# Residual-input loads moved from the sync queue to the scalar queue, and layer-norm input prefetch on the sync queue issued earlier in later passes

A Trainium2 kernel in raw Bass for eight cores, reviewed for correctness before it was run.

## The reference

~~~python
import numpy as np
import jax
import jax.numpy as jnp
def _softmax(x, axis=-1):
    return jax.nn.softmax(x, axis=axis)
def _gelu(x):
    return jax.nn.gelu(x, approximate=True)
def _silu(x):
    return jax.nn.silu(x)
def _sigmoid(x):
    return jax.nn.sigmoid(x)
def _layernorm(x, axis=-1, eps=1e-5):
    m = jnp.mean(x, axis=axis, keepdims=True)
    v = jnp.var(x, axis=axis, keepdims=True)
    return (x - m) / jnp.sqrt(v + eps)
def _scatter_add(tgt, idx, src, axis=0):
    return tgt.at[idx].add(src)
def _segment_sum(src, seg, n):
    return jax.ops.segment_sum(src, seg, n)
kernel_name = 'mk_recurrent_d1_jaxref_2048_8c30a0'
def setup_inputs(seed: int = 0):
    np.random.seed(seed)
    _w = jnp.asarray
    def _L0_attn_setup():
        import jax, jax.numpy as jnp
        import numpy as np
        B, S, H, D = (2, 4096, 16, 128)
        HID = H * D
        C = 128
        EPS = 1e-06
        key = jax.random.key(seed)
        ks = jax.random.split(key, 9)
        sc = 0.02
        w = lambda k: jax.random.normal(k, (HID, HID), jnp.float32) * sc
        return {'x': jax.random.normal(ks[0], (B, S, HID), jnp.float32), 'Wq': w(ks[1]), 'bq': jnp.zeros((HID,), jnp.float32), 'Wk': w(ks[2]), 'bk': jnp.zeros((HID,), jnp.float32), 'Wv': w(ks[3]), 'bv': jnp.zeros((HID,), jnp.float32), 'Wo': w(ks[4]), 'bo': jnp.zeros((HID,), jnp.float32)}
    _L0_attn_in = _L0_attn_setup()
    def _L0_ffn_setup():
        import jax, jax.numpy as jnp
        import numpy as np
        EPS = 1e-05
        key = jax.random.key(seed)
        k1, k2 = jax.random.split(key)
        B, S, D_IN, D_OUT = (8, 2048, 2048, 2048)
        x = jax.random.normal(k1, (B, S, D_IN), dtype=jnp.float32)
        W = jax.random.normal(k2, (D_IN, D_OUT), dtype=jnp.float32)
        ln_w = jnp.ones((D_IN,), dtype=jnp.float32)
        ln_b = jnp.zeros((D_IN,), dtype=jnp.float32)
        return {'x': x, 'W': W, 'ln_w': ln_w, 'ln_b': ln_b}
    _L0_ffn_in = _L0_ffn_setup()
    _d = {
        "L0_attn_x": _L0_attn_in["x"],
        "L0_attn_Wq": _L0_attn_in["Wq"],
        "L0_attn_bq": _L0_attn_in["bq"],
        "L0_attn_Wk": _L0_attn_in["Wk"],
        "L0_attn_bk": _L0_attn_in["bk"],
        "L0_attn_Wv": _L0_attn_in["Wv"],
        "L0_attn_bv": _L0_attn_in["bv"],
        "L0_attn_Wo": _L0_attn_in["Wo"],
        "L0_attn_bo": _L0_attn_in["bo"],
        "L0_ffn_W": _L0_ffn_in["W"],
        "L0_ffn_ln_w": _L0_ffn_in["ln_w"],
        "L0_ffn_ln_b": _L0_ffn_in["ln_b"],
    }
    _x0 = _d["L0_attn_x"]
    _d["L0_attn_x"] = jax.random.normal(jax.random.fold_in(jax.random.key(seed), 1), (8, 4096, 2048), dtype=_x0.dtype)
    del _x0
    return _d
def reference(L0_attn_x, L0_attn_Wq, L0_attn_bq, L0_attn_Wk, L0_attn_bk, L0_attn_Wv, L0_attn_bv, L0_attn_Wo, L0_attn_bo, L0_ffn_W, L0_ffn_ln_w, L0_ffn_ln_b):
    def _L0_attn_ref(x, Wq, bq, Wk, bk, Wv, bv, Wo, bo):
        import jax, jax.numpy as jnp
        import numpy as np
        B, S, H, D = (2, 4096, 16, 128)
        HID = H * D
        C = 128
        EPS = 1e-06
        Bx, Sx, hid = x.shape
        NC = Sx // C
        q = (x @ Wq + bq).reshape(Bx, Sx, H, D)
        k = (x @ Wk + bk).reshape(Bx, Sx, H, D)
        v = (x @ Wv + bv).reshape(Bx, Sx, H, D)
        qf = jax.nn.elu(q) + 1.0
        kf = jax.nn.elu(k) + 1.0
        qf = qf.reshape(Bx, NC, C, H, D)
        kf = kf.reshape(Bx, NC, C, H, D)
        vc = v.reshape(Bx, NC, C, H, D)
        kv = jnp.einsum('bnchd,bnche->bnhde', kf, vc)
        kv_ex = jnp.cumsum(kv, axis=1) - kv
        ksum = kf.sum(axis=2)
        ksum_ex = jnp.cumsum(ksum, axis=1) - ksum
        inter = jnp.einsum('bnchd,bnhde->bnche', qf, kv_ex)
        z_inter = jnp.einsum('bnchd,bnhd->bnch', qf, ksum_ex)
        A = jnp.einsum('bnchd,bnkhd->bnhck', qf, kf)
        causal = jnp.tril(jnp.ones((C, C), dtype=bool))
        A = jnp.where(causal[None, None, None], A, 0.0)
        intra = jnp.einsum('bnhck,bnkhe->bnche', A, vc)
        z_intra = jnp.swapaxes(A.sum(-1), 2, 3)
        out = (inter + intra) / (z_inter + z_intra + EPS)[..., None]
        out = out.reshape(Bx, Sx, hid)
        return out @ Wo + bo
    def _L0_ffn_ref(x, W, ln_w, ln_b):
        import jax, jax.numpy as jnp
        import numpy as np
        EPS = 1e-05
        mean = jnp.mean(x, axis=-1, keepdims=True)
        var = jnp.mean(jnp.square(x - mean), axis=-1, keepdims=True)
        xn = (x - mean) * jax.lax.rsqrt(var + EPS) * ln_w + ln_b
        scale = jnp.mean(jnp.abs(W))
        Wq = jnp.clip(jnp.round(W / scale), -1.0, 1.0)
        Wq = jax.lax.stop_gradient(Wq - W) + W
        return jnp.einsum('bsi,io->bso', xn, Wq)
    x = L0_attn_x
    xn = _layernorm(x, axis=-1)
    s = _L0_attn_ref(xn, L0_attn_Wq, L0_attn_bq, L0_attn_Wk, L0_attn_bk, L0_attn_Wv, L0_attn_bv, L0_attn_Wo, L0_attn_bo)
    g = _silu(_L0_ffn_ref(xn, L0_ffn_W, L0_ffn_ln_w, L0_ffn_ln_b))
    x = x + s * g
    return x
~~~

## The kernel before

This version passed the check below.

Parts that the change does not touch are left out, as marked.

~~~python
import numpy as np
import ml_dtypes
from contextlib import ExitStack
import concourse.bass as bass
import concourse.mybir as mybir
from concourse.bass_utils import run_bass_kernel_spmd
F32 = mybir.dt.float32
BF16 = mybir.dt.bfloat16
AF = mybir.ActivationFunctionType
ALU = mybir.AluOpType
AX = mybir.AxisListType.X
S = 4096
D = 2048
H = 16
T = 1024
NP = S // T
NT = D // 128
MT = T // 128
EPS_LN = 1e-5
EPS_AT = 1e-6
N_CORES = 8
NG = 160
QK0 = 32
FO0 = 96
NCHUNK = 20
LAST_SLOT = 68
NB = 3
VP = 258
VM = H // 2 * VP
HC = 129
SCALE_SLOT = 18
def tern_slot(hb):
    return 21 + 2 * hb
TERN_AT = {tern_slot(hb): hb for hb in range(32)}
C_AT = {tern_slot(8 * n + 7) + 2: n for n in range(4)}
B_AT = {tern_slot(8 * n + 7) + 3: n for n in range(4)}
def abs_step(a):
    return 16 + 2 * a if a < 8 else QK0 + 2 * (a - 8) + 1
ABS_AT = {abs_step(a): a for a in range(16)}
def ln_step(p, m):
    return 122 + 4 * m if p == 0 else 108 + 6 * m
LN_AT = [{ln_step(p, m): (p + 1) * MT + m for m in range(MT)} if p + 1 < NP else {}
         for p in range(NP)]
def of_fo(i):
    n, m = divmod(i - FO0, 16)
    return n, m % 8, m >= 8
def turn_of_banks():
# ... lines 48 to 58 left out
TURN = turn_of_banks()
PLACE = {what: k for k, what in enumerate(TURN)}
# ... lines 61 to 64 left out
def slot_units(t):
    hh, r = divmod(t, 4)
    def head(h, s):
        return (h, s) if 0 <= h < H else None
    if r == 0:
        return head(hh - 2, 1), head(hh - 1, 0), None
# ... lines 71 to 75 left out
def build_nc():
    nc = bass.Bass("TRN2", target_bir_lowering=False, dynamic_dma_scratch_size=8192)
    x_in = nc.dram_tensor("x", [S, D], F32, kind="ExternalInput")
    y_out = nc.dram_tensor("y", [S, D], F32, kind="ExternalOutput")
    wv_in = nc.dram_tensor("w_v", [4, 128, 8192], F32, kind="ExternalInput")
    wqk_in = nc.dram_tensor("w_qk", [8, 128, 8192], F32, kind="ExternalInput")
    wo_in = nc.dram_tensor("w_o", [4, 128, 8192], F32, kind="ExternalInput")
    wf_in = nc.dram_tensor("w_f", [4, 128, 8192], F32, kind="ExternalInput")
    bq_in = nc.dram_tensor("b_q", [128, NT], F32, kind="ExternalInput")
    bk_in = nc.dram_tensor("b_k", [128, NT], F32, kind="ExternalInput")
    bv_in = nc.dram_tensor("b_v", [128, D], F32, kind="ExternalInput")
    bo_in = nc.dram_tensor("b_o", [128, D], F32, kind="ExternalInput")
    lnw_in = nc.dram_tensor("lnw", [128, NT], F32, kind="ExternalInput")
    lnb_in = nc.dram_tensor("lnb", [128, NT], F32, kind="ExternalInput")
    identb_in = nc.dram_tensor("identb", [128, 128], BF16, kind="ExternalInput")
    maskb_in = nc.dram_tensor("maskb", [128, 128], BF16, kind="ExternalInput")
    wscf = nc.dram_tensor("wscf", [4, 128, 8192], BF16, kind="Internal")
    with ExitStack() as ctx:
        e_ = ctx.enter_context
        def sb(name, shape, dt, cx=None):
            return (cx or ctx).enter_context(nc.sbuf_tensor(name, shape, dt))
# ... lines 97 to 100 left out
        brow = [sb(f"brow{i}", [128, 512], F32) for i in range(2)]
        xy = [sb(f"xy{i}", [128, 512], F32) for i in range(4)]
        identb = sb("identb_s", [128, 128], BF16)
        maskb = sb("maskb_s", [128, 128], BF16)
# ... lines 105 to 148 left out
        pj = [e_(nc.psum_tensor(f"pj{i}", [128, 512], F32)) for i in range(NB)]
        px = [e_(nc.psum_tensor(f"px{i}", [128, 512], F32)) for i in range(2)]
        pa = e_(nc.psum_tensor("pa", [128, 512], F32))
        po = e_(nc.psum_tensor("po", [128, 512], F32))
        pz = e_(nc.psum_tensor("pz", [128, 512], F32))
        pxt = [t.ap().bitcast(BF16) for t in px]
        ptr = pxt + [t.ap().bitcast(BF16) for t in (pa, po)]
        def sem(name):
            return e_(nc.semaphore(name))
# ... lines 158 to 161 left out
        s_xt = [sem(f"xt{i}") for i in range(2)]
        s_xr = [sem(f"xr{i}") for i in range(4)]
        s_ys = [sem(f"ys{i}") for i in range(4)]
        s_br = [sem(f"br{i}") for i in range(2)]
        s_ot = [sem(f"ot{i}") for i in range(4)]
# ... lines 167 to 177 left out
        s_aseq = sem("aseq")
        s_evq = sem("evq")
        s_silu = sem("silu")
        s_abs = sem("abs")
        s_wp = sem("wp")
        s_xc = sem("xc")
        s_c3 = sem("c3")
        s_cb = sem("cb")
        s_s0 = sem("s0")
        s_s13 = sem("s13")
        s_r = sem("r")
        s_r2 = sem("r2")
        s_vseq = sem("vseq")
        s_vini = sem("vini")
        s_lnb = sem("lnb")
        s_kq = sem("kq")
        s_vev = sem("vev")
        s_fev = sem("fev")
        s_oev = sem("oev")
        s_yd = sem("yd")
        s_kft = sem("kft")
        s_am = sem("am")
        s_ch = sem("ch")
        s_st = sem("st")
        s_nrm = sem("nrm")
        s_bn = sem("bn")
        s_xn = sem("xn")
        s_ter = sem("ter")
        s_wsum = sem("wsum")
        s_thr = sem("thr")
        INI_ALL = 5 * 16
        def xbuf(p):
            return big[(2 * p) % 3]
        def vbuf(p):
            return big[(2 * p + 1) % 3]
        def outs(p, h, s):
            return bass.AP(vbuf(p), s * 4 * VM + h * 128,
                           [[MT * VM, 128], [VM, 4], [1, 128]])
        def kv_out(u, j):
            if j < 3:
                return px[u % 2][:, j * HC:(j + 1) * HC]
            return pz[:, u % 2 * HC:(u % 2 + 1) * HC]
        def o_out(j):
            if j < 3:
                return po[:, j * HC:(j + 1) * HC]
            return pz[:, 2 * HC:3 * HC]
        def blocks(ap):
            return ap.rearrange("p (j c) -> p j c", c=128)
        block = e_(nc.Block())
        @block.sync
        def _(sync):
            def load_first(m):
                if m >= 4:
                    sync.wait_ge(s_xn, m - 3)
                sync.dma_start(out=xfirst[m % 4][:, :],
                               in_=x_in[m * 128:(m + 1) * 128, :]
                               ).then_inc(s_x[m % 4], 16)
            def load_x(g):
                if g % MT == 0:
                    sync.wait_ge(s_nrm, g // MT * 32)
                    for b in range(4):
                        sync.wait_ge(s_ot[b], 16 * 8 * (g // MT))
                sync.wait_ge(s_xn, g - 1)
                sync.dma_start(out=xln[g % 2][:, :],
                               in_=x_in[g * 128:(g + 1) * 128, :]
                               ).then_inc(s_x[g % 2], 16)
            def transpose_x(g):
                p, m = divmod(g, MT)
                if m == 0:
                    sync.wait_ge(s_mm, (p - 1) * NG)
                sync.wait_ge(s_xn, g + 1)
                sync.dma_start_transpose(
                    out=xbuf(p)[:, 0:NT * T].rearrange(
                        "p (i t) -> p i t", t=T)[:, :, m * 128:(m + 1) * 128],
                    in_=xn[g % 2][:, :]).then_inc(s_xt[g % 2], 16)
            def load_bias(p, e):
                k = p * 8 + e
                if 2 <= e < 6:
                    sync.wait_ge(s_vev, p * 32 + (e - 1) * 8)
                elif e >= 6:
                    sync.wait_ge(s_oev, p * 32 + (e - 5) * 8)
                elif p > 0:
                    sync.wait_ge(s_oev, (p - 1) * 32 + (e + 3) * 8)
                src = (bv_in, bo_in)[e // 4]
                n = e % 4
                sync.dma_start(
                    out=brow[k % 2][:, :],
                    in_=src[:, n * 512:(n + 1) * 512]
                    ).then_inc(s_br[k % 2], 16)
            def transpose_out(u, p, h, s):
                sync.wait_ge(s_nrm, u + 1)
                sync.dma_start_transpose(out=outs(p, h, s), in_=otok[u % 4][:, :]
                                         ).then_inc(s_ot[u % 4], 16)
            def load_piece(k):
                n, q = divmod(k % 16, 4)
                if k < 2:
                    sync.wait_ge(s_xn, MT)
                elif k < 18:
                    sync.wait_ge(s_abs, k - 1)
                else:
                    sync.wait_ge(s_wst[k % 2], 16 * ((k - 16) // 2))
                sync.dma_start(out=stg[k % 2][:, :],
                               in_=wf_in[n, :, q * D:(q + 1) * D]
                               ).then_inc(s_stg[k % 2], 16)
            def store_piece(b):
                n, q = divmod(b, 4)
                sync.wait_ge(s_wp, 2 * b + 2)
                sync.dma_start(out=wscf[n, :, q * D:(q + 1) * D],
                               in_=wpr[b % 2][:, 0:D]
                               ).then_inc(s_wst[b % 2], 16)
            def load_xr(p, n, m):
                k = (p * 4 + n) * 8 + m
                if k >= 4:
                    sync.wait_ge(s_ys[k % 4], 16 * (k // 4))
                g = p * MT + m
                sync.dma_start(out=xy[k % 4][:, :],
                               in_=x_in[g * 128:(g + 1) * 128, n * 512:(n + 1) * 512]
                               ).then_inc(s_xr[k % 4], 16)
            def ternary(i):
                t = i - QK0
                if i == 13:
                    sync.wait_ge(s_mm, 12)
                    load_piece(0)
                    load_piece(1)
                if i - 1 in ABS_AT:
                    load_piece(ABS_AT[i - 1] + 2)
                if t - 1 in TERN_AT and TERN_AT[t - 1] % 2 == 1:
                    store_piece(TERN_AT[t - 1] // 2)
                if t - 2 in TERN_AT and TERN_AT[t - 2] % 2 == 1:
                    b = TERN_AT[t - 2] // 2
                    if b < 14:
                        load_piece(b + 18)
            load_first(0)
            load_first(1)
            load_bias(0, 0)
            sync.wait_ge(s_w[0][1], 16)
            load_first(2)
            sync.wait_ge(s_w[0][2], 16)
            load_first(3)
            load_bias(0, 1)
            for m in range(4, MT):
                load_first(m)
            for p in range(NP):
                for i in range(NG):
                    if p == 0:
                        ternary(i)
                    if i in (8, 16, 24, 32):
                        load_bias(p, i // 8 + 1)
                    if QK0 <= i <= QK0 + LAST_SLOT:
                        z = slot_units(i - QK0)[0]
                        if z:
                            transpose_out(unit(p, *z), p, *z)
                    if i < FO0:
                        continue
                    n, m, o = of_fo(i)
                    if not o and m < 4:
                        load_xr(p, n, m)
                    if o and 2 <= m < 6:
                        load_xr(p, n, m + 2)
                    if i + 5 in LN_AT[p]:
                        load_x(LN_AT[p][i + 5])
                    if i - 2 in LN_AT[p] and p > 0:
                        transpose_x(LN_AT[p][i - 2])
                    if o and m == 7:
                        if n < 2:
                            load_bias(p, 6 + n)
                        elif p + 1 < NP:
                            load_bias(p + 1, n - 2)
        @block.gpsimd
        def _(gpsimd):
            def load_chunk(c):
                p, ci = divmod(c, NCHUNK)
                sl = c % 3
                if c >= 3:
                    gpsimd.wait_ge(s_mm, 8 * (c - 2))
                if ci < 4:
                    src = wv_in[ci, :, :]
                elif ci < 12:
                    src = wqk_in[ci - 4, :, :]
                elif ci % 2 == 0:
                    n = (ci - 12) // 2
                    src = wscf[n, :, :]
                    if p == 0:
                        gpsimd.wait_ge(s_wst[0], 16 * (2 * n + 2))
                        gpsimd.wait_ge(s_wst[1], 16 * (2 * n + 2))
                else:
                    src = wo_in[(ci - 12) // 2, :, :]
                for j in range(4):
                    gpsimd.dma_start(out=ring[sl][:, j * D:(j + 1) * D],
                                     in_=src[:, j * D:(j + 1) * D]
                                     ).then_inc(s_w[sl][j], 16)
            def store_y(k):
                pn, m = divmod(k, 8)
                p, n = divmod(pn, 4)
                g = p * MT + m
                gpsimd.wait_ge(s_yd, k + 1)
                gpsimd.dma_start(
                    out=y_out[g * 128:(g + 1) * 128, n * 512:(n + 1) * 512],
                    in_=xy[k % 4][:, :]).then_inc(s_ys[k % 4], 16)
            load_chunk(0)
            gpsimd.wait_ge(s_xn, 5)
            load_chunk(1)
            gpsimd.wait_ge(s_mm, 6)
            load_chunk(2)
            for p in range(NP):
                for i in range(NG):
                    c = p * NCHUNK + (i + 1) // 8 + 2
                    if i % 8 == 7 and c < NP * NCHUNK:
                        load_chunk(c)
                    k = p * NG + i - 1
                    if k > FO0 and (k % NG == NG - 1 or i - 1 >= FO0):
                        n, m, o = of_fo(k % NG)
                        if o:
                            store_y((k // NG * 4 + n) * 8 + m)
            store_y(NP * 32 - 1)
            for i in range(4):
                gpsimd.wait_ge(s_ys[i], 16 * (NP * 32 // 4))
        @block.scalar
        def _(scalar):
            chain = 0
            def chained(i):
                nonlocal chain
                chain += 1
                i.then_inc(s_aseq, 1)
                scalar.wait_ge(s_aseq, chain)
            def ln_rs(g):
                i = g % 2
                p, m = divmod(g, MT)
                r2c = (p % 2) * MT + m
                scalar.wait_ge(s_bn, g + 1)
                chained(scalar.activation(lst[i][:, 0:1], mv[i][:, 1:2], AF.Ln,
                                          bias=eps_ln[:, :]))
                scalar.activation(lst[i][:, 1:2], lst[i][:, 0:1], AF.Exp, scale=-0.5
                                  ).then_inc(s_r, 1)
                chained(scalar.activation(lst[i][:, 2:3], lst[i][:, 0:1], AF.Exp,
                                          scale=-1.0))
                chained(scalar.activation(lst[i][:, 3:4], mv[i][:, 1:2], AF.Ln,
                                          bias=eps_ln[:, :], scale=lst[i][:, 2:3]))
                scalar.activation(r2[:, r2c:r2c + 1], lst[i][:, 3:4], AF.Exp,
                                  scale=-0.5).then_inc(s_r2, 1)
            def evict_qk(p, t):
                h, r = divmod(t, 4)
                j = p * 64 + t
                b = (bq, bk)[r // 2]
                scalar.wait_ge(s_mm, p * NG + QK0 + t + 1)
                bank = pj[PLACE["g", p * NG + QK0 + t] % NB]
                if j >= 2:
                    scalar.wait_ge(s_kq, j - 1)
                if p > 0 and t < 2:
                    scalar.wait_ge(s_yd, p * 32)
                scalar.activation(ee[j % 2][:, :], bank[:, :], AF.Exp,
                                  bias=b[:, h:h + 1])
                scalar.activation(er[j % 2][:, :], bank[:, :], AF.Relu,
                                  bias=b[:, h:h + 1]).then_inc(s_evq, 1)
            def state_first(u, h):
                if u % 2 == 1:
                    scalar.wait_ge(s_st, u)
                elif u >= 32:
                    scalar.wait_ge(s_st, u - 30)
                if u >= 2:
                    scalar.wait_ge(s_out, u - 1)
                scalar.copy(kvb[u % 2][:, 0:HC], state[:, h * HC:(h + 1) * HC]
                            ).then_inc(s_s0, 1)
            def state_rest(u):
                scalar.wait_ge(s_ch, u + 1)
                scalar.copy(kvb[u % 2][:, HC:4 * HC], ch[:, :]).then_inc(s_s13, 1)
            def attention(p, t):
                _, a, kv = slot_units(t)
                if a:
                    state_first(unit(p, *a), a[0])
                if kv:
                    state_rest(unit(p, *kv))
            def silu(p, n, m):
                j = (p * 4 + n) * 8 + m
                scalar.wait_ge(s_fev, j + 1)
                if j >= 8:
                    scalar.wait_ge(s_yd, j - 7)
                scalar.activation(sg[m][:, :], tf[j % 2][:, :], AF.Silu
                                  ).then_inc(s_silu, 1)
            def abs_piece(a):
                scalar.wait_ge(s_stg[a % 2], 16 * (a // 2 + 1))
                scalar.activation(stg[a % 2][:, :], stg[a % 2][:, :], AF.Abs,
                                  accum_out=wstat[:, a:a + 1]).then_inc(s_abs, 1)
            def weigh_piece(hb):
                b = hb // 2
                scalar.wait_ge(s_ter, hb + 1)
                for i in range(2):
                    c0 = (hb % 2) * 1024 + i * 512
                    k = (2 * hb + i) % 16
                    last = scalar.activation(
                        wpr[b % 2][:, c0:c0 + 512],
                        tern[b % 4][:, c0:c0 + 512], AF.Copy, scale=lnw[:, k:k + 1])
                last.then_inc(s_wp, 1)
            def ternary(i):
                t = i - QK0
                if i in ABS_AT:
                    abs_piece(ABS_AT[i])
                if t - 1 in TERN_AT:
                    weigh_piece(TERN_AT[t - 1])
                if t in C_AT:
                    n = C_AT[t]
                    scalar.wait_ge(s_cmm, n + 1)
                    if n > 0:
                        scalar.wait_ge(s_bmm, n)
                    scalar.copy(c3[0:3, :], pj[PLACE["c", n] % NB][0:3, :]
                                ).then_inc(s_c3, 1)
                if t in B_AT:
                    n = B_AT[t]
                    scalar.wait_ge(s_bmm, n + 1)
                    scalar.copy(c_b[:, n * 512:(n + 1) * 512],
                                pj[PLACE["b", n] % NB][:, :]).then_inc(s_cb, 1)
            def copy_x(m):
                p = m // MT
                for half in range(2):
                    scalar.wait_ge(s_tr, 2 * m + half + 1)
                    last = scalar.copy(
                        xbuf(p)[:, 0:NT * T].rearrange("p (i t) -> p i t", t=T)[
                            :, half * 8:half * 8 + 8,
                            m % MT * 128:(m % MT + 1) * 128],
                        blocks(ptr[(2 * m + half) % 4][:, :]))
                last.then_inc(s_xc, 1)
            scalar.dma_start(out=identb[:, :], in_=identb_in[:, :]).then_inc(s_id, 16)
            scalar.dma_start(out=maskb[:, :], in_=maskb_in[:, :]).then_inc(s_ini, 16)
            scalar.dma_start(out=bq[:, :], in_=bq_in[:, :]).then_inc(s_ini, 16)
            scalar.dma_start(out=bk[:, :], in_=bk_in[:, :]).then_inc(s_ini, 16)
            scalar.dma_start(out=lnw[:, :], in_=lnw_in[:, :]).then_inc(s_ini, 16)
            scalar.dma_start(out=lnb[:, :], in_=lnb_in[:, :]).then_inc(s_ini, 16)
            scalar.wait_ge(s_vini, 1)
            scalar.activation(first_ln[:, :], eps_ln[:, :], AF.Ln)
            ln_rs(0)
            for m in range(MT):
                copy_x(m)
                if m <= 2:
                    ln_rs(m + 1)
                if 2 <= m < MT - 2:
                    ln_rs(m + 2)
            scalar.wait_ge(s_ini, INI_ALL)
            for p in range(NP):
                for i in range(NG):
                    t = i - QK0
                    if QK0 <= i < FO0:
                        evict_qk(p, t)
                    if 0 <= t <= LAST_SLOT:
                        attention(p, t)
                    if i >= FO0:
                        n, m, o = of_fo(i)
                        if not o:
                            silu(p, n, m)
                    if p == 0:
                        ternary(i)
                    if i in LN_AT[p]:
                        ln_rs(LN_AT[p][i])
                    if i - 3 in LN_AT[p] and p == 0:
                        copy_x(LN_AT[p][i - 3])
        @block.vector
        def _(vector):
            chain = 0
            def chained(i):
                nonlocal chain
                chain += 1
                i.then_inc(s_vseq, 1)
                vector.wait_ge(s_vseq, chain)
            def ln_stats(g):
                i = g % 2
                if g < MT:
                    xs = xfirst[g % 4]
                    vector.wait_ge(s_x[g % 4], 16 * (g // 4 + 1))
                else:
                    xs = xln[i]
                    vector.wait_ge(s_x[i], 16 * (2 + (g - MT) // 2 + 1))
                for j in range(4):
                    last = vector.bn_stats(bst[i][:, j * 6:(j + 1) * 6],
                                           xs[:, j * 512:(j + 1) * 512])
                chained(last)
                if g >= 2:
                    vector.wait_ge(s_r2, g - 1)
                vector.bn_aggr(mv[i][:, :], bst[i][:, :]).then_inc(s_bn, 1)
            def ln_apply(g):
                i = g % 2
                xs = xfirst[g % 4] if g < MT else xln[i]
                vector.wait_ge(s_r, g + 1)
                if g == MT:
                    vector.wait_ge(s_cb, 4)
                if 2 <= g < 2 * MT + 2:
                    vector.wait_ge(s_tr, 2 * (g - 1))
                elif g >= 2 * MT + 2:
                    vector.wait_ge(s_xt[i], 16 * ((g - 2 * MT) // 2))
                vector.tensor_scalar(xn[i][:, :], xs[:, :], mv[i][:, 0:1],
                                     lst[i][:, 1:2], ALU.subtract, ALU.mult
                                     ).then_inc(s_xn, 1)
            def evict_v(p, n, m):
                k = p * 8 + n
                vector.wait_ge(s_mm, p * NG + n * 8 + m + 1)
                if m == 0:
                    vector.wait_ge(s_br[k % 2], 16 * (k // 2 + 1))
                dst = bass.AP(vbuf(p), m * VM + n * 2 * VP,
                              [[MT * VM, 128], [VP, 2], [130, 2], [1, 128]])
                def heads(ap):
                    return ap.rearrange("p (a b c) -> p a b c", b=2, c=128)
                vector.tensor_tensor(dst, heads(pj[PLACE["g", p * NG + n * 8 + m] % NB][:, :]),
                                     heads(brow[k % 2][:, :]), ALU.add).then_inc(s_vev, 1)
            def ones_v(p):
                vector.wait_ge(s_mm, p * NG + 1)
                vector.memset(bass.AP(vbuf(p), 128,
                                      [[MT * VM, 128], [VM, MT], [VP, H // 2], [1, 2]]), 1.0)
            def finish_qk(p, t):
                h, r = divmod(t, 4)
                s = r % 2
                u = unit(p, h, s)
                j = p * 64 + t
                dst = (qh, kh)[r // 2][h % 2]
                vector.wait_ge(s_evq, j + 1)
                if u >= 4:
                    vector.wait_ge(s_a, u - 3)
                    if r < 2:
                        vector.wait_ge(s_out, u - 3)
                vector.scalar_tensor_tensor(
                    dst[:, s * 512:(s + 1) * 512], ee[j % 2][:, :], 1.0,
                    er[j % 2][:, :], ALU.min, ALU.add).then_inc(s_kq, 1)
            def k_tokens(u):
                vector.wait_ge(s_kt, u + 1)
                if u >= 2:
                    vector.wait_ge(s_kv, u - 1)
                vector.tensor_copy(ktok[u % 2][:, :], pxt[u % 2][:, 0:512]
                                   ).then_inc(s_kft, 1)
            def mask(u):
                vector.wait_ge(s_a, u + 1)
                if u >= 2:
                    vector.wait_ge(s_out, u - 1)
                vector.tensor_tensor(
                    blocks(am[u % 2][:, :]), blocks(pa[:, :]),
                    maskb[:, :].unsqueeze(1).broadcast_to([128, 4, 128]),
                    ALU.mult).then_inc(s_am, 1)
            def states(u, h):
                st = state[:, h * HC:(h + 1) * HC]
                vector.wait_ge(s_kv, u + 1)
                if u > 0:
                    vector.wait_ge(s_s13, u)
                    vector.wait_ge(s_st, u)
                chained(vector.tensor_tensor(ch[:, 0:HC], st, kv_out(u, 0), ALU.add))
                chained(vector.tensor_tensor(ch[:, HC:2 * HC], ch[:, 0:HC],
                                             kv_out(u, 1), ALU.add))
                vector.tensor_tensor(ch[:, 2 * HC:3 * HC], ch[:, HC:2 * HC],
                                     kv_out(u, 2), ALU.add).then_inc(s_ch, 1)
                vector.wait_ge(s_ch, u + 1)
                vector.wait_ge(s_s0, u + 1)
                vector.tensor_tensor(st, ch[:, 2 * HC:3 * HC], kv_out(u, 3), ALU.add
                                     ).then_inc(s_st, 1)
            def normalise(u, h):
                zc, vc = (128, 0) if h % 2 == 0 else (0, 1)
                first = po[:, 0:3 * HC].rearrange("p (j c) -> p j c", c=HC)
                z, r = zi[0], zi[1]
                vector.wait_ge(s_out, u + 1)
                vector.tensor_scalar(z[:, 0:3], first[:, :, zc], EPS_AT, None, ALU.add)
                chained(vector.tensor_scalar(z[:, 3:4], o_out(3)[:, zc:zc + 1], EPS_AT,
                                             None, ALU.add))
                chained(vector.reciprocal(r[:, :], z[:, :]))
                if u >= 4:
                    vector.wait_ge(s_ot[u % 4], 16 * (u // 4))
                vector.tensor_tensor(
                    blocks(otok[u % 4][:, 0:384]), first[:, :, vc:vc + 128],
                    r[:, 0:3].unsqueeze(2).broadcast_to([128, 3, 128]), ALU.mult)
                vector.tensor_scalar(otok[u % 4][:, 384:512], o_out(3)[:, vc:vc + 128],
                                     r[:, 3:4], None, ALU.mult).then_inc(s_nrm, 1)
            def attention(p, t):
# ... lines 643 to 685 left out
            def evict_f(p, n, m):
                j = (p * 4 + n) * 8 + m
                i = FO0 + n * 16 + m
                vector.wait_ge(s_mm, p * NG + i + 1)
                if j >= 2:
                    vector.wait_ge(s_silu, j - 1)
                if p == 0 and m == 0:
                    vector.wait_ge(s_cb, n + 1)
                if n == 0 and m == 0:
                    vector.wait_ge(s_r2, (p + 1) * MT)
                r2c = (p % 2) * MT + m
# ... lines 697 to 700 left out
            def evict_o(p, n, m):
                j = (p * 4 + n) * 8 + m
                i = FO0 + n * 16 + 8 + m
                k = p * 8 + 4 + n
                vector.wait_ge(s_mm, p * NG + i + 1)
# ... lines 706 to 714 left out
                chained(vector.tensor_tensor(to[j % 2][:, :], to[j % 2][:, :],
                                             sg[m][:, :], ALU.mult))
                vector.wait_ge(s_xr[j % 4], 16 * (j // 4 + 1))
                vector.tensor_tensor(xy[j % 4][:, :], to[j % 2][:, :], xy[j % 4][:, :],
                                     ALU.add).then_inc(s_yd, 1)
            vector.memset(eps_ln[:, :], EPS_LN)
# ... lines 721 to 730 left out
            for p in range(NP):
                for i in range(NG):
                    t = i - QK0
                    if p == 0 and i + 4 < MT:
                        ln_stats(i + 4)
                    if p == 0 and i + 3 < MT:
                        ln_apply(i + 3)
                    if p == 0 and i == QK0:
                        vector.wait_ge(s_ini, INI_ALL)
                        split_lnb()
# ... lines 741 to 744 left out
                    if 0 <= t <= LAST_SLOT:
                        attention(p, t)
                    if QK0 <= i < FO0:
                        finish_qk(p, t)
                    if i >= FO0:
                        n, m, o = of_fo(i)
                        if o:
                            evict_o(p, n, m)
                        else:
                            evict_f(p, n, m)
                    if p == 0:
# ... lines 756 to 759 left out
                        if t in TERN_AT:
                            ternary(TERN_AT[t])
                    if i in LN_AT[p]:
                        ln_stats(LN_AT[p][i])
                    if i - 1 in LN_AT[p]:
                        ln_apply(LN_AT[p][i - 1])
        @block.tensor
        def _(tensor):
            def take_bank(what):
                k = PLACE[what]
                if k >= NB:
# ... lines 771 to 775 left out
                    elif kind == "b":
                        tensor.wait_ge(s_cb, n + 1)
                    else:
                        p, i = divmod(n, NG)
                        if i < QK0:
                            tensor.wait_ge(s_vev, p * 32 + i + 1)
                        elif i < FO0:
                            tensor.wait_ge(s_evq, p * 64 + i - QK0 + 1)
                        elif (i - FO0) % 16 < 8:
                            tensor.wait_ge(
                                s_fev, p * 32 + (i - FO0) // 16 * 8 + i % 8 + 1)
                        else:
                            tensor.wait_ge(
                                s_oev, p * 32 + (i - FO0) // 16 * 8 + i % 8 + 1)
                return pj[k % NB]
            def wait_chunk(c, j):
                tensor.wait_ge(s_w[c % 3][j], 16 * (c // 3 + 1))
            def rows(p, i, c, src, m):
                bank = take_bank(("g", p * NG + i))
                for k in range(NT):
                    if p == 0 and i + 1 < MT and k == (8 if i == 0 else 4):
                        transpose_x(i + 1)
                    if i % 8 == 0 and k % 4 == 0:
                        wait_chunk(c, k // 4)
                    last = tensor.matmul(
# ... lines 801 to 803 left out
            def columns(p, h, r, c):
# ... lines 805 to 808 left out
                for k in range(NT):
                    if h % 2 == 0 and r % 2 == 0 and k % 8 == 0:
                        wait_chunk(c, r + k // 8)
                    last = tensor.matmul(
# ... lines 813 to 908 left out
            for p in range(NP):
# ... lines 910 to 915 left out
                for i in range(NG):
                    t = i - QK0
                    c = p * NCHUNK + i // 8
                    if i < MT:
                        if p == 0:
                            tensor.wait_ge(s_xc, i + 1)
                        elif p == 1:
                            tensor.wait_ge(s_xc, MT + i + 1)
                        else:
                            g = (p - 2) * MT + i
                            tensor.wait_ge(s_xt[g % 2], 16 * (g // 2 + 1))
                    if i == QK0 + 4:
                        tensor.wait_ge(s_vev, (p + 1) * 32)
                    if i == FO0 + 8:
                        tensor.wait_ge(s_ot[0], 16 * 8 * (p + 1))
                        tensor.wait_ge(s_ot[2], 16 * 8 * (p + 1))
                    if i == FO0 + 12:
                        tensor.wait_ge(s_ot[1], 16 * 8 * (p + 1))
                        tensor.wait_ge(s_ot[3], 16 * 8 * (p + 1))
                    if i < QK0:
                        rows(p, i, c, xtile, i % 8)
                    elif i < FO0:
                        columns(p, t // 4, t % 4, c)
                    elif of_fo(i)[2]:
                        rows(p, i, c, otile, i % 8)
                    else:
                        rows(p, i, c, xtile, i % 8)
                    if 0 <= t <= LAST_SLOT:
                        attention(p, t)
                    if p == 0:
                        ternary(t)
                        if i - 3 in LN_AT[p]:
                            transpose_x(LN_AT[p][i - 3])
    return nc
_NC_CACHE = {}
def _get_nc():
    if "nc" not in _NC_CACHE:
        _NC_CACHE["nc"] = build_nc()
    return _NC_CACHE["nc"]
def kernel(L0_attn_x, L0_attn_Wq, L0_attn_bq, L0_attn_Wk, L0_attn_bk,
# ... lines 956 to 966 left out
    def row(v):
        return np.ascontiguousarray(np.tile(
# ... lines 969 to 993 left out
~~~

## The change

The sync queue carries layer-norm loads, crossbar transposes, bias rows and residual tiles, so a residual load waiting for its `xy` buffer can hold up everything behind it. The change moves `load_xr` to the scalar queue, after that step's activation work, with the same buffer and semaphore protocol. With the sync queue freer, the next pass's `x` tiles are fetched ten steps before their layer-norm step instead of five in passes 1 and 2. Pass 0 keeps five steps.

~~~diff
--- before.py
+++ after.py
@@ -284,16 +284,8 @@
                 sync.wait_ge(s_wp, 2 * b + 2)
                 sync.dma_start(out=wscf[n, :, q * D:(q + 1) * D],
                                in_=wpr[b % 2][:, 0:D]
                                ).then_inc(s_wst[b % 2], 16)
-            def load_xr(p, n, m):
-                k = (p * 4 + n) * 8 + m
-                if k >= 4:
-                    sync.wait_ge(s_ys[k % 4], 16 * (k // 4))
-                g = p * MT + m
-                sync.dma_start(out=xy[k % 4][:, :],
-                               in_=x_in[g * 128:(g + 1) * 128, n * 512:(n + 1) * 512]
-                               ).then_inc(s_xr[k % 4], 16)
             def ternary(i):
                 t = i - QK0
                 if i == 13:
                     sync.wait_ge(s_mm, 12)
@@ -329,14 +321,11 @@
                             transpose_out(unit(p, *z), p, *z)
                     if i < FO0:
                         continue
                     n, m, o = of_fo(i)
-                    if not o and m < 4:
-                        load_xr(p, n, m)
-                    if o and 2 <= m < 6:
-                        load_xr(p, n, m + 2)
-                    if i + 5 in LN_AT[p]:
-                        load_x(LN_AT[p][i + 5])
+                    ahead = 5 if p == 0 else 10
+                    if i + ahead in LN_AT[p]:
+                        load_x(LN_AT[p][i + ahead])
                     if i - 2 in LN_AT[p] and p > 0:
                         transpose_x(LN_AT[p][i - 2])
                     if o and m == 7:
                         if n < 2:
@@ -485,8 +474,16 @@
                     n = B_AT[t]
                     scalar.wait_ge(s_bmm, n + 1)
                     scalar.copy(c_b[:, n * 512:(n + 1) * 512],
                                 pj[PLACE["b", n] % NB][:, :]).then_inc(s_cb, 1)
+            def load_xr(p, n, m):
+                k = (p * 4 + n) * 8 + m
+                if k >= 4:
+                    scalar.wait_ge(s_ys[k % 4], 16 * (k // 4))
+                g = p * MT + m
+                scalar.dma_start(out=xy[k % 4][:, :],
+                               in_=x_in[g * 128:(g + 1) * 128, n * 512:(n + 1) * 512]
+                               ).then_inc(s_xr[k % 4], 16)
             def copy_x(m):
                 p = m // MT
                 for half in range(2):
                     scalar.wait_ge(s_tr, 2 * m + half + 1)
@@ -528,8 +525,13 @@
                     if i in LN_AT[p]:
                         ln_rs(LN_AT[p][i])
                     if i - 3 in LN_AT[p] and p == 0:
                         copy_x(LN_AT[p][i - 3])
+                    if i >= FO0:
+                        if not o and m < 4:
+                            load_xr(p, n, m)
+                        if o and 2 <= m < 6:
+                            load_xr(p, n, m + 2)
         @block.vector
         def _(vector):
             chain = 0
             def chained(i):
~~~

## The check

The check is the build for the chip, then a run in the instruction-level simulator with its race detector on. The run must end, and the outputs must be finite and agree with the reference within bounds. The ways it can end:

A. it passes
B. a data race: two accesses to the same memory (SBUF, PSUM or DRAM) that nothing orders, a PSUM bank conflict among them
C. a semaphore race: a wait that different increments can meet, or an increment or clear that is not ordered with a wait and can change what the wait sees
D. deadlock or hang: instructions wait on each other for ever, whether the build finds the cycle, the simulator stops, or the run times out
E. NaN or inf turns up in an output or on the way
F. wrong values: finite, but they differ from the reference by more than the check allows
G. a read of memory that was never written or still holds another tile's data, or an access out of bounds
H. the build refuses the kernel: no space, an operand or instruction that the hardware rules do not allow, or a check of the builder such as low-precision accumulation
I. the chip stops the program with an error

## The review, before the run

**1. `load_x` with the new lead (least trusted).** `LN_AT[p]` for p = 1, 2 has keys 108 + 6m. With `ahead = 5 if p == 0 else 10`, sync now issues these loads at i = 98, 104, …, 140. Before the change they were at 103, 109, …, 145.

The first load of each pass has `g % MT == 0`, so it carries the gate `sync.wait_ge(s_nrm, g // MT * 32)` and, for all four b, `sync.wait_ge(s_ot[b], 16 * 8 * (g // MT))`. For p = 1, g = 16, so the gate asks for `s_nrm` ≥ 64 and every `s_ot[b]` ≥ 256. That means all 64 output transposes of passes 0 and 1 have landed.

Only `transpose_out` increments `s_ot`, and the same sync queue issues it, for `QK0 <= i <= QK0 + LAST_SLOT`, that is up to i = 100. `slot_units` for r == 0 returns `head(hh - 2, 1)` first. Unit (15, 1) therefore needs hh = 17, t = 68, i = 100.

At i = 98 in pass 1, sync has issued at most 32 + 31 = 63 transposes. The four waits need 4 × 16 = 64. With units numbered 2h + s the missing one is u = 63, so `s_ot[3]` stops at 15 × 16 = 240 against 256. Any other numbering still leaves one of the four short.

The Trainium skill's big-picture page says each engine runs its own instruction stream and meets the others only through semaphores. No other queue can issue this transpose, and sync cannot step over its wait to reach i = 100.

`s_nrm` does not rescue it. `normalise(63)` needs `s_ot[3]` ≥ 16 × 15 = 240, which is available, so `s_nrm` can reach 64 and the block falls on `s_ot`.

The stop then spreads. Tensor at `i == FO0 + 12` waits for `s_ot[3]` ≥ 256 and stays there. Vector, scalar and gpsimd run dry behind it. At the old lead, i = 103 came after i = 100, so the gate could be met. Pass 0 loads at 117 + 4m and is safe.

**2. `load_xr` on scalar.**
- **Reuse of `xy[k % 4]`:** `scalar.wait_ge(s_ys[k % 4], 16 * (k // 4))` orders the load after the store of k − 4. `evict_o` waits for `s_xr[j % 4]` ≥ 16(j // 4 + 1) before reading. At most one load per semaphore is in flight. Safe.
- **Coverage:** m < 4 in the F half gives m = 0..3, and m = 2..5 in the O half with `m + 2` gives 4..7. That is 8 loads per n, and k stays in order. Safe.
- **Names:** `n, m, o` are set earlier in the same iteration under `if i >= FO0`. Safe.
- **New blocking on scalar, F half:** for n ≥ 1 the load at step i needs the store of the tile evicted at step i − 4, which gpsimd issues in its iteration i − 3; for n = 0 any tile it needs is from the previous pass. Its chunk waits up to there need at most `s_mm` of finished steps. No cycle.
- **New blocking on scalar, O half:** the load needs the tile evicted at i − 2, stored by gpsimd in iteration i − 1. That iteration has i % 8 of 1..4 and so loads no chunk. No cycle.
- **Pass 0 ternary path:** gpsimd's `s_wst` wait at i = 111 needs pieces weighed by i = 100, and the one at i = 127 needs pieces weighed by i = 116. Scalar reaches both without needing stores from later gpsimd iterations. Safe.

**3. Other points.**
- Crossbar transposes are still issued only from sync, so no second transpose stream appears.
- `xln[g % 2]` reuse stays behind `s_xn` ≥ g − 1. The other loads of the pass carry only that wait, and step 98 comes before them.
- Shapes, dtypes, slices and arithmetic are unchanged. PSUM use and bank order are untouched.

The pass 0 paths checked above raise no race or bad read, so the first failure is the stop in pass 1.

Chances: A 2%, B 1%, C 0.5%, D 95%, E 0.3%, F 0.4%, G 0.4%, H 0.3%, I 0.1%.

Forecast: D

## The result

The version deadlocked.

~~~text
DeadlockException: Deadlock detected!
simulate(): machine quiescent with 5 timeline(s) still parked — deadlock:
  core 0 I-17592: parked on SemWait { wait: SyncWait { sync_type: semaphore, id: 133, ant_name: Some("ot3"), wait_mode: sem_ge_imm, wait_value: Some(256), wait_reg: None }, receive_overhead_ns: 12 }
  core 0 I-2605: parked on SemWait { wait: SyncWait { sync_type: semaphore, id: 172, ant_name: Some("bn"), wait_mode: sem_ge_imm, wait_value: Some(17), wait_reg: None }, receive_overhead_ns: 4 }
  core 0 I-334: parked on SemWait { wait: SyncWait { sync_type: semaphore, id: 133, ant_name: Some("ot3"), wait_mode: sem_ge_imm, wait_value: Some(256), wait_reg: None }, receive_overhead_ns: 0 }
  core 0 I-7112: parked on SemWait { wait: SyncWait { sync_type: semaphore, id: 138, ant_name: Some("mm"), wait_mode: sem_ge_imm, wait_value: Some(269), wait_reg: None }, receive_overhead_ns: 11 }
  core 0 I-833: parked on SemWait { wait: SyncWait { sync_type: semaphore, id: 166, ant_name: Some("yd"), wait_mode: sem_ge_imm, wait_value: Some(37), wait_reg: None }, receive_overhead_ns: 8 }
  Core 0: SP waits for an instruction of its own.
  Core 0: SP is stuck at I-334 (EventSemaphore, just before kernel.py:241): ot3 (Sem133) is 240 and must be >= 256. SP I-338 (DmaTransposeAnt, kernel.py:269) would add 16, but comes 4 instructions after this wait, on the same engine; 16 more instructions would add to it.
  Core 0: DVE is stuck at I-7112 (EventSemaphore, just before kernel.py:712): mm (Sem138) is 268 and must be >= 269. PE I-17609 (Matmult, kernel.py:802) would add 1, but comes 17 instructions after I-17592, where PE is stuck; 371 more instructions would add to it.
  Core 0: ACT is stuck at I-2605 (EventSemaphore, just before kernel.py:397): bn (Sem172) is 16 and must be >= 17. DVE I-7128 (BNStatsAggregate, kernel.py:556) would add 1, but comes 16 instructions after I-7112, where DVE is stuck; 15 more instructions would add to it.
  Core 0: PL is stuck at I-833 (EventSemaphore, just before kernel.py:363): yd (Sem166) is 36 and must be >= 37. DVE I-7120 (TensorTensor, kernel.py:720) would add 1, but comes 8 instructions after I-7112, where DVE is stuck; 91 more instructions would add to it.
  Core 0: PE is stuck at I-17592 (EventSemaphore, just before kernel.py:802): ot3 (Sem133) is 240 and must be >= 256. SP I-338 (DmaTransposeAnt, kernel.py:269) would add 16, but comes 4 instructions after I-334, where SP is stuck; 16 more instructions would add to it.
~~~

## The repair

A later version passed the same check. Against the failing version:

~~~diff
--- before.py
+++ after.py
@@ -35,18 +35,22 @@
 C_AT = {tern_slot(8 * n + 7) + 2: n for n in range(4)}
 B_AT = {tern_slot(8 * n + 7) + 3: n for n in range(4)}
 def abs_step(a):
     return 16 + 2 * a if a < 8 else QK0 + 2 * (a - 8) + 1
 ABS_AT = {abs_step(a): a for a in range(16)}
 def ln_step(p, m):
     return 122 + 4 * m if p == 0 else 108 + 6 * m
 LN_AT = [{ln_step(p, m): (p + 1) * MT + m for m in range(MT)} if p + 1 < NP else {}
          for p in range(NP)]
+def x_step(p, m):
+    return ln_step(p, m) - (5 if p == 0 else 6 if m == 0 else 10)
+X_AT = [{x_step(p, m): (p + 1) * MT + m for m in range(MT)} if p + 1 < NP else {}
+        for p in range(NP)]
 def of_fo(i):
     n, m = divmod(i - FO0, 16)
     return n, m % 8, m >= 8
 def turn_of_banks():
     turn = []
     for g in range(NP * NG):
         turn.append(("g", g))
         t = g - QK0
         if t == SCALE_SLOT:
@@ -316,21 +320,20 @@
                     if i in (8, 16, 24, 32):
                         load_bias(p, i // 8 + 1)
                     if QK0 <= i <= QK0 + LAST_SLOT:
                         z = slot_units(i - QK0)[0]
                         if z:
                             transpose_out(unit(p, *z), p, *z)
                     if i < FO0:
                         continue
                     n, m, o = of_fo(i)
-                    ahead = 5 if p == 0 else 10
-                    if i + ahead in LN_AT[p]:
-                        load_x(LN_AT[p][i + ahead])
+                    if i in X_AT[p]:
+                        load_x(X_AT[p][i])
                     if i - 2 in LN_AT[p] and p > 0:
                         transpose_x(LN_AT[p][i - 2])
                     if o and m == 7:
                         if n < 2:
                             load_bias(p, 6 + n)
                         elif p + 1 < NP:
                             load_bias(p + 1, n - 2)
         @block.gpsimd
         def _(gpsimd):
~~~

## Which parts matter

Each of these was run through the same check:

- only the part of the repair at lines 44 to 44 (from `def of_fo(i):`) of the failing version: deadlocked, as before

## Why

**The lines.** The fault is `ahead = 5 if p == 0 else 10`, together with the gate inside `load_x` that the change left alone:

`if g % MT == 0:` … `sync.wait_ge(s_nrm, g // MT * 32)` … `sync.wait_ge(s_ot[b], 16 * 8 * (g // MT))`

**Counting it out.** In pass 1, `ln_step` gives 108 + 6m, and `LN_AT[1]` maps 108 to g = 16. With a lead of 10, sync calls `load_x(16)` at i = 98. The gate then asks for `s_nrm` ≥ 64 and each `s_ot[b]` ≥ 256. There are 32 output transposes per pass, spread over four semaphores by `u % 4`. The value 256 therefore means all 16 of a semaphore's transposes from passes 0 and 1 have landed.

Only `transpose_out` adds to `s_ot`, and sync issues it too. The last one of a pass is in slot t = 68: `head(hh - 2, 1)` with hh = 17 is head 15, half 1, at i = 100. In sync's program order the wait stands at i = 98 and the transpose that satisfies it at i = 100.

**How the message fits.** SP is stuck at I-334 with `ot3` at 240, which is 15 × 16. The missing 16 is I-338, "comes 4 instructions after this wait, on the same engine". The three waits on `ot0` to `ot2` stand before it in the loop over b, and the `s_nrm` wait stands before that loop. SP had passed all of them.

The other four engines stop as a consequence:
- **PE** waits for `ot3` ≥ 256 at `if i == FO0 + 12:`, i = 108, ahead of that step's matmuls. `mm` is 268 = 160 + 108, so steps 0 to 107 of pass 1 are done.
- **DVE** waits in `evict_o` at i = 108 for `mm` ≥ 269. PE's increment comes after PE's own wait.
- **ACT** is in `ln_rs(16)` at i = 108 and waits for `bn` ≥ 17. DVE's `ln_stats(16)` comes after `evict_o` in that same iteration.
- **PL** waits for `yd` ≥ 37 in `store_y(36)`, at i = 109. DVE's increment is at the end of the stuck `evict_o`.

Pass 0 is not affected: its first load is at 122 − 5 = 117. The earlier version was not affected either: with a lead of 5 the load came at 103, after the transpose at 100.

**The repair.** `x_step` gives the first tile of a later pass a lead of 6, so `load_x(16)` moves from 98 to 102. The last `transpose_out` now precedes the gate in sync's order. The other leads are as in the failing version: 5 in pass 0, and 10 for m ≥ 1 in the later passes (i = 104, 110, …, 140). The move from 98 to 102, and the like one in pass 2, are all that changes in the schedule.

The definitions alone, the part at line 44, were run and deadlocked as before, because nothing reads `X_AT` there. The use line, `if i in X_AT[p]:`, makes the move take effect, and it needs the definitions. The use line alone is not run.

This is a cure: the gate keeps its values and becomes reachable. Moving `load_xr` to the scalar queue is not part of the fault. The repair leaves that move in place, and the repaired version passes.

**Not settled.** The allocation of `xln` is left out, so what the gate protects is not shown. By code order, a lead of 8 would also do, since `transpose_out` precedes `load_x` within an iteration; not run.

## On a chip

It would hang on a chip as well: sync's own in-order stream holds every remaining increment behind the wait, so `s_ot[3]` can never reach 256 and the run would end in an execution timeout. This rests on the code and on the Trainium skill's "Debugging Trainium Hangs", which names unsatisfiable semaphore waits as a cause of kernel hangs; it was not run on a chip.

## The review in hindsight

The review was right, in both letter and cause. The deciding step was to turn the new lead into a step number and set it against the last producer on the same queue: "At i = 98 in pass 1, sync has issued at most 32 + 31 = 63 transposes. The four waits need 4 × 16 = 64."

It named `s_ot[3]` at "15 × 16 = 240 against 256", which are the figures in the tool's message. It ruled out `s_nrm` as the blocker by checking that `normalise(63)` needs `s_ot[3]` only at 240. It also placed tensor's stop at `i == FO0 + 12`.

It treated the more visible edit, `load_xr` on the scalar queue, as safe after counting reuse distances. The repaired version keeps that edit and passes. "Vector, scalar and gpsimd run dry behind it" is not worked out engine by engine, but the forecast does not depend on it.

## What to carry to other kernels

When a prefetch is issued earlier, recompute the step of every trip and look for waits that only some trips carry, such as a gate on the first tile of a pass. For each such wait, find which queue issues the increments and where the last one needed stands. If that is the same queue at a later point, the wait can never be met, however the other engines run. Here a lead of 10 was fine for the ungated tiles, and only the gated first tile needed a shorter one.
